# A change to a kernel

A Trainium2 kernel in raw Bass. Each change is traced through the code before it is run; then its result is given, and at the end why.

## The inputs

The reference program's inputs, by name, type and shape:

~~~text
x: float32 [8, 256, 128]
cond_64: float32 [8, 64]
mask_BxS_bf1: bool [8, 256]
L0_cond_g_norm: float32 [128]
L0_cond_Wq: float32 [128, 1024]
L0_cond_Wkv: float32 [128, 128]
L0_cond_q_scale: float32 [64]
L0_cond_k_scale: float32 [64]
L0_cond_null_attn_bias: float32 [16]
L0_cond_w0: float32 [1, 128]
L0_cond_b0: float32 [128]
L0_cond_g0: float32 [128]
L0_cond_w1: float32 [128, 128]
L0_cond_b1: float32 [128]
L0_cond_g1: float32 [128]
L0_cond_w2: float32 [128, 16]
L0_cond_b2: float32 [16]
L0_cond_Wout: float32 [1024, 128]
L0_cond_g_out: float32 [128]
L0_ffn_clip_x: float32 [1]
L0_ffn_clip_down: float32 [1]
L0_ffn_w_gate: float32 [352, 128]
L0_ffn_w_up: float32 [352, 128]
L0_ffn_w_down: float32 [128, 352]
~~~

## The kernel

This version passes the check below. Parts that the changes do not touch are left out, as marked.

~~~python
from contextlib import ExitStack
import concourse.bass as bass
from concourse import mybir
F32 = mybir.dt.float32
F32R = mybir.dt.float32r
BF16 = mybir.dt.bfloat16
I8 = mybir.dt.int8
I32 = mybir.dt.int32
U8 = mybir.dt.uint8
U16 = mybir.dt.uint16
ALU = mybir.AluOpType
ACT = mybir.ActivationFunctionType
AX = mybir.AxisListType
P = 128
B, N, C = 8, 256, 128
H, D = 16, 64
HP = H // 2
I = 352
IT = -(-I // P)
IL = I - (IT - 1) * P
SCALE = 8.0
EPS = 1e-5
QMAX = 127.0
ALL_KEYS = 0x0101
NEG = -1.0e38
KEYS1 = N + 2
KEYS0 = P + 2
KEYS = KEYS1 + KEYS0
BW = N + 1
TABW = N + P - 1
L_EXP, L_RECIP, L_NORM, L_TRANS, L_EVAC, L_VAL, L_OUT = 1, 2, 2, 5, 6, 8, 9
Q_FIRST = 4
Q_SQUARE, Q_POWER, Q_NORMALISE, Q_TRANS, Q_SPLIT = 1, 2, 3, 4, 5
NULLS = [(par, at, w) for par in range(2) for at, w in ((0, 1), (KEYS1 - 1, 2), (KEYS - 1, 1))]
FLUSH = 16
class Step:
    def __init__(self, b, parity, h, kind="loop"):
        self.b, self.parity, self.h, self.kind = b, parity, h, kind
        self.live = kind != "flush"
        self.next = (b + 1, 1 - parity) if kind in ("loop", "first") else None
        self.prev = (b - 1, 1 - parity) if kind != "first" else None
    def head(self, lag):
        h = self.h - lag
        if h >= 0:
            return (self.b * H + h, self.parity, h) if self.live else None
        return ((self.b - 1) * H + h + H, 1 - self.parity, h + H) if self.kind != "first" else None
    def quarter(self, lag):
        h = self.h - lag - Q_FIRST
        if h % 4 or not (self.next if h >= 0 else self.kind in ("loop", "last")):
            return None
        n, parity = self.next if h >= 0 else (self.b, self.parity)
        q = h % H // 4
        return 4 * n + q, q, parity
    def pair(self, lag):
        h = self.h - lag
        return self.b * HP + h // 2 if h >= 0 else (self.b - 1) * HP + (h + H) // 2
def held(eng, sem, value, passed):
    eng.wait_ge(sem, value)
    eng.sem_inc(passed, 1)
def over_batches(eng, step):
    for h in range(H):
        step(Step(0, 0, h, "first"))
    with eng.Fori(0, (B - 2) // 2) as i:
        for h in range(H):
            step(Step(2 * i + 1, 1, h))
        for h in range(H):
            step(Step(2 * i + 2, 0, h))
    for h in range(H):
        step(Step(B - 1, 1, h, "last"))
    for h in range(FLUSH):
        step(Step(B, 0, h, "flush"))
def build(nc, x, cond, mask, g_norm, Wq, Wkv, q_scale, k_scale, null_bias, w0, b0, g0, w1, b1, g1, w2, b2,
          Wout, g_out, clip_x, clip_down, w_gate, w_up, w_down, out):
    table_dram = nc.dram_tensor("relative_table", [H, TABW], F32, kind="Internal")
    with ExitStack() as ctx:
        def sb(name, shape, dt=F32):
            return ctx.enter_context(nc.sbuf_tensor(name, shape, dt))
        def sem(name):
            return ctx.enter_context(nc.semaphore(name))
# ... lines 80 to 88 left out
        X = sb("X", [P, 2 * B, C])
# ... lines 90 to 92 left out
        wkv = sb("wkv", [P, 2 * D])
        wout = sb("wout", [P, HP, C])
        gout = sb("gout", [P, 1])
        condk = sb("condk", [P, D])
# ... lines 97 to 99 left out
        vcol = sb("vcol", [P, 1])
        vnull = sb("vnull", [P, HP, H])
        unull = sb("unull", [H, C])
        nb = sb("nb", [P, H])
# ... lines 104 to 146 left out
        qn = sb("qn", [P, 8, D])
        qTh = [sb(f"qTh{i}", [P, HP, N], F32R) for i in range(2)]
        qTl = [sb(f"qTl{i}", [P, HP, N], F32R) for i in range(2)]
        score = sb("score", [P, 4, KEYS])
        negmax = sb("negmax", [P, 2, H, 2])
        rowsum = sb("rowsum", [P, 2, H, 2])
        rrow = sb("rrow", [P, 2, H, 2])
        pT = sb("pT", [P, 4, 3 * P])
        oT = sb("oT", [P, 2, HP, N])
        pnT = sb("pnT", [H, N])
        ost = sb("ost", [P, 2, 6])
# ... lines 158 to 183 left out
        bank = [ctx.enter_context(nc.psum_tensor(f"bank{i}", [P, 512], F32)) for i in range(8)]
        score_ps, trans_ps = bank[0:2], bank[2:4]
        val_ps, q_ps, qT_ps, misc = bank[4], bank[5], bank[6], bank[7]
        def y_out(s, t):
            return q_ps[:, 0:P] if t and s.kind == "flush" else misc[:, t * P:t * P + P]
        def null_out(s):
            return qT_ps[0:H, 0:N] if s.kind == "flush" else misc[0:H, N:2 * N]
        gate_ps, up_ps, down_ps = bank[0:3], bank[3:6], bank[6:8]
        q_ps0 = [bank[i] for i in (5, 2, 3, 4)]
# ... lines 193 to 201 left out
        null_v, null_p, null_t, null_a = sem("null_v"), sem("null_p"), sem("null_t"), sem("null_a")
        w_v, w_p, w_t, w_a, ffn_w = sem("w_v"), sem("w_p"), sem("w_t"), sem("w_a"), sem("ffn_w")
        x_stat, x_aggr, x_eps, x_rstd, x_norm = (sem(n) for n in ("x_stat", "x_aggr", "x_eps", "x_rstd", "x_norm"))
        xT_done, xT_ready, xT_low, kv_done, kv_ready = (sem(n) for n in (
# ... lines 206 to 213 left out
        s_done, scored, exped, inverted, normed = (sem(n) for n in (
            "s_done", "scored", "exped", "inverted", "normed"))
        pT_done, pT_ready, o_done, oT_ready = (sem(n) for n in ("pT_done", "pT_ready", "o_done", "oT_ready"))
        n_done, n_ready, y_done, y_stat, y_aggr, y_eps, y_rstd, y_norm, yT_done, yT_ready, y_max = (sem(n) for n in (
            "n_done", "n_ready", "y_done", "y_stat", "y_aggr", "y_eps", "y_rstd", "y_norm", "yT_done", "yT_ready",
            "y_max"))
        f_v, f_p, f_a, xq_ready, gu_done, gate_ready, h_ready, hmax_ready, hq_ready, down_done, res_ready = (
            sem(n) for n in ("f_v", "f_p", "f_a", "xq_ready", "gu_done", "gate_ready", "h_ready", "hmax_ready",
                             "hq_ready", "down_done", "res_ready"))
# ... lines 223 to 227 left out
        def row(v):
            return v.partition_broadcast(P)
        def col(v):
            return v.rearrange("(p a) -> p a", a=1)
# ... lines 232 to 264 left out
        def _(pool):
# ... lines 266 to 276 left out
            def power(src, dst, n, width, before, clamped, done, eps):
                before()
                if eps:
                    pool.tensor_scalar(src, src, EPS, 1.0, ALU.add, ALU.mult).then_inc(clamped, 1)
                else:
                    pool.tensor_scalar(src, src, 1e-24, None, ALU.max).then_inc(clamped, 1)
                pool.wait_ge(clamped, n + 1)
                pool.tensor_tensor(dst, src, neghalf[:, 0:width], ALU.pow).then_inc(done, 1)
            def x_power(n):
                power(mv[:, :, 1], rstd[:, :], n, 2, lambda: held(pool, x_aggr, 2 * (n + 1), pool_passed), x_eps, x_rstd, True)
            def k_power(n):
                power(kn2[:, :], rk[:, :], n, 2, lambda: held(pool, k_n2, 2 * (n + 1), pool_passed), k_clamp, k_rk, False)
            def q_power(c, q):
                power(qn2[:, q, :], rq[:, q, :], c, 8, lambda: held(pool, q_n2, c + 1, pool_passed), q_clamp, q_rq, False)
            def y_power(m):
                power(omv[:, :, 1], ors[:, :], m, 2, lambda: held(pool, y_aggr, 2 * (m + 1), pool_passed), y_eps, y_rstd, True)
            def mlp_power(layer):
                pool.wait_ge(mlp_v, 3 + 4 * layer)
                power(mmv[:, :, 1], mrs[:, :], 2 * layer, 2, lambda: None, mlp_p, mlp_p, True)
# ... lines 296 to 307 left out
            def step(s):
                if s.next and s.h == 5:
                    k_power(s.next[0])
                if quarter := s.quarter(Q_POWER):
                    c, q, _ = quarter
                    q_power(c, q)
                if head := s.head(L_NORM):
                    g, par, h = head
                    held(pool, inverted, g + 1, pool_passed)
                    for t, cols in ((1, slice(0, N + 1)), (0, slice(KEYS1, KEYS1 + P + 1))):
                        pool.tensor_scalar(prob[:, par, h, cols], prob[:, par, h, cols], rrow[:, par, h, t:t + 1],
                                           1.0, ALU.mult, ALU.mult).then_inc(normed, 1)
                if s.kind == "last" and s.h == 10:
                    pool.wait_ge(n_done, s.b)
                    pool.memset(wrow[:, 0:2, IT - 1, :], 0.0).then_inc(w_pad, 1)
                    pool.memset(wrow[:, 2, IT - 1, IL:P], 0.0).then_inc(w_pad, 1)
                if s.next and s.h == 0:
                    x_power(s.next[0])
                if s.prev and s.h == 12:
                    y_power(s.prev[0])
            over_batches(pool, step)
            def over_partitions(k):
                pool.wait_ge(f_v, 1 + 4 * k)
                pool.partition_all_reduce(gmax[:, k:k + 1], amax[:, k:k + 1], P,
                                          bass.bass_isa.ReduceOp.absmax).then_inc(f_p, 1)
            over_partitions(0)
            for k in range(4):
                pool.wait_ge(last_ready, 2 * (k + 1))
                pool.tensor_tensor(hT[:, IT - 1, 512 * k:512 * k + 512], last_gate[:, k % 2, :], last_up[:, k % 2, :],
                                   ALU.mult).then_inc(last_done, 1)
            over_partitions(1)
            for k in range(3):
                pool.wait_ge(scaled, k + 1)
                pool.tensor_tensor(res[:, 4 * k:4 * k + 4, :], res[:, 4 * k:4 * k + 4, :], X[:, 4 * k:4 * k + 4, :],
                                   ALU.add).then_inc(res_ready, 1)
        @block.scalar
        def _(act):
            for dst, src in ((w0b[:, :], row(w0[0])), (b0b[:, :], row(b0)), (g0b[:, :], row(g0))):
                act.dma_start(dst, src).then_inc(ld_mlp0, 16)
            act.dma_start(w1s[:, :], w1).then_inc(ld_w1, 16)
            def xT_evac(n, par):
                act.wait_ge(xT_done, n + 1)
                act.copy(xTh[par][:, :], misc[:, 0:N]).then_inc(xT_ready, 1)
                act.copy(xTr[:, :], misc[:, 0:N][:, ::-1]).then_inc(xT_ready, 1)
            def kv_evac(n):
                act.wait_ge(kv_done, n + 1)
                act.copy(kv[:, :, :], misc[:, N:2 * N].rearrange("p (t c) -> p t c", t=2)).then_inc(kv_ready, 1)
            def v_copy(n, par):
                if not isinstance(n, int) or n > 1:
                    act.wait_ge(o_done, HP * (n - 1))
                act.wait_ge(kv_ready, n + 1)
                act.copy(val[par][:, :, :], kv[:, :, D:2 * D]).then_inc(v_ready, 1)
            def kT_evac_hi(n, par):
                act.wait_ge(kT_done, n + 1)
                keysT = misc[:, :].rearrange("p (a k) -> p a k", a=2)
                act.copy(kTh[par][:, :, 1:N + 1], keysT).then_inc(kT_hi, 1)
                act.copy(kTh[par][:, :, KEYS1 + 1:KEYS1 + P + 1], keysT[:, :, P:N]).then_inc(kT_hi, 1)
            def q_square(c, ps):
                act.wait_ge(q_done, c + 1)
                act.wait_ge(q_n2, c) if not isinstance(c, int) or c > 0 else None
                act.activation(sq[:, :, :], ps[:, :].rearrange("p (h d) -> p h d", d=D), ACT.Square).then_inc(q_sq, 1)
            def qT_evac_hi(c, q, par):
                act.wait_ge(qT_done, c + 1)
                act.copy(qTh[par][:, 4 * (q // 2):4 * (q // 2) + 4, P * (q % 2):P * (q % 2) + P],
                         qT_ps[:, :].rearrange("p (k i) -> p k i", k=4)).then_inc(qT_hi, 1)
            def mlp_silu(layer, meanwhile):
                act.wait_ge(mlp_v, 5 + 4 * layer)
                act.activation(hid[:, :, :], hidn[:, :, :], ACT.Silu).then_inc(mlp_a, 1)
                meanwhile()
                act.wait_ge(mlp_t, 2 * layer + 1)
                act.copy(hidT[:, :], bank[0][:, 0:N]).then_inc(mlp_a, 1)
            act.wait_ge(consts, 2)
            act.activation(table_load[:, 0:1], neghalf[:, 0:1], ACT.Silu)
            mlp_silu(0, lambda: None)
            act.wait_ge(proj_ready, 2)
            act.copy(wqh[:, :], wq[:, :]).then_inc(wq_high, 1)
            xT_evac(0, 0)
            kv_evac(0)
            mlp_silu(1, lambda: q_square(0, q_ps0[0]))
            act.activation(table_load[:, 1:2], neghalf[:, 0:1], ACT.Exp)
            act.wait_ge(null_t, 1)
            for par, at, w in NULLS:
                act.copy(kTh[par][:, :, at:at + w],
                         misc[:, 0:2 * P].rearrange("p (a k) -> p a k", a=2)[:, :, 0:w]).then_inc(null_a, 1)
            q_square(1, q_ps0[1])
            kT_evac_hi(0, 0)
            v_copy(0, 0)
            for q in range(2):
                qT_evac_hi(q, q, 0)
                q_square(q + 2, q_ps0[q + 2])
            def ffn_weights(h):
                if h in (3, 4, 5):
                    k = h - 3
                    act.wait_ge(w_t, k + 1)
                    act.copy(wT[:, k, :, :], score_ps[k % 2][:, 0:IT * P].rearrange("p (t c) -> p t c", t=IT))\
                       .then_inc(w_a, 1)
                if h == 6:
                    act.wait_ge(w_t, 4)
                    act.copy(sdrow[:, :], score_ps[1][:, 0:C]).then_inc(w_a, 1)
            def step(s):
                if head := s.head(L_EVAC):
                    g, par, h = head
                    act.wait_ge(pT_done, g + 1)
                    pair = s.pair(L_EVAC)
                    if not isinstance(pair, int) or pair > 1:
                        act.wait_ge(o_done, pair - 1)
                    act.copy(pT[:, h % 4, :], trans_ps[h % 2][:, 0:3 * P]).then_inc(pT_ready, 1)
                if s.next:
                    n, par = s.next
                    if s.h == 3:
                        xT_evac(n, par)
                    if s.h == 4:
                        kv_evac(n)
                    if s.h == 8:
                        kT_evac_hi(n, par)
                    if s.h == 10:
                        v_copy(n, par)
                if quarter := s.quarter(Q_SQUARE):
                    q_square(quarter[0], q_ps)
                if quarter := s.quarter(Q_SPLIT):
                    qT_evac_hi(*quarter)
                if s.kind == "first":
                    if s.h in (2, 4):
                        q = 1 + s.h // 2
                        qT_evac_hi(q, q, 0)
                    if s.h == 14:
                        act.wait_ge(unull_done, 1)
                        act.copy(unull[:, :], misc[0:H, 0:C]).then_inc(unull_ready, 1)
                    if s.h == 15:
                        act.wait_ge(ld_misc, 16 * 5)
                        act.activation(sig[:, :], clips[:, :], ACT.Exp, scale=-1.0).then_inc(sig_exp, 1)
                if s.kind == "flush":
                    ffn_weights(s.h)
                if s.prev and s.h == 10:
                    m, _ = s.prev
                    act.wait_ge(n_done, m + 1)
                    act.copy(pnT[:, :], null_out(s)).then_inc(n_ready, 1)
                if head := s.head(L_EXP):
                    g, par, h = head
                    for t, cols in ((1, slice(0, N + 1)), (0, slice(KEYS1, KEYS1 + P + 1))):
                        act.wait_ge(scored, 2 * g + (1 if t else 2))
                        act.activation(prob[:, par, h, cols], score[:, h % 4, cols], ACT.Exp, scale=-1.0,
                                       bias=negmax[:, par, h, t:t + 1],
                                       accum_out=rowsum[:, par, h, t:t + 1]).then_inc(exped, 1)
            over_batches(act, step)
            act.activation(table_load[:, 2:3], neghalf[:, 0:1], ACT.Silu)
            for k in range(4):
                for f in range(IT):
                    n = k * (IT - 1) + f
                    act.wait_ge(gu_done, k * IT + f + 1)
                    if k + f == 0:
                        act.wait_ge(f_v, 4)
                    if f < IT - 1:
                        if n > 1:
                            act.wait_ge(h_ready, n - 1)
                        act.activation(gate[:, n % 2, :], gate_ps[f][:, :], ACT.Silu,
                                       scale=sgu[:, 0, f:f + 1]).then_inc(gate_ready, 1)
                    else:
                        if k > 1:
                            act.wait_ge(last_done, k - 1)
                        if k < 2:
# ... lines 469 to 480 left out
        def _(pe):
            def xT_make(n):
                pe.wait_ge(x_norm, 2 * (n + 1))
                for t in range(2):
                    last = pe.transpose(misc[:, t * P:t * P + P], xn[:, t, :], ident[:, :])
                last.then_inc(xT_done, 1)
            def kv_make(n):
                pe.wait_ge(xT_ready, 2 * (n + 1))
                for t in range(2):
                    last = pe.matmul(misc[:, N + t * P:N + t * P + P], xTr[:, t * P:t * P + P], wkv[:, :],
                                     start=True, stop=True)
                last.then_inc(kv_done, 1)
            def kT_make(n):
                pe.wait_ge(kz_ready, n + 1)
                for a in range(2):
                    for t in range(2):
                        last = pe.transpose(misc[:, a * N + t * P:a * N + t * P + P], kz[:, t, a * P:a * P + P],
                                            ident[:, :])
                last.then_inc(kT_done, 1)
            def q_make(c, q, par, ps):
                if not isinstance(c, int) or c >= 4:
                    pe.wait_ge(q_norm, c)
                for xx, ww in ((xTh, wqh), (xTh, wql), (xTl, wqh)):
                    last = pe.matmul(ps[:, :], xx[par][:, P * (q % 2):P * (q % 2) + P],
                                     ww[:, 512 * (q // 2):512 * (q // 2) + 512], start=xx is xTh and ww is wqh,
                                     stop=xx is xTl)
                last.then_inc(q_done, 1)
            def qT_make(c):
                pe.wait_ge(q_norm, c + 1)
                if not isinstance(c, int) or c > 0:
                    pe.wait_ge(qT_lo, c)
                for k in range(4):
                    last = pe.transpose(qT_ps[:, k * P:k * P + P], qn[:, 2 * k:2 * k + 2, :].rearrange("p a d -> p (a d)"),
                                        ident[:, :])
                last.then_inc(qT_done, 1)
            def mlp_turn(layer):
                pe.wait_ge(mlp_a, 2 * layer + 1)
                for t in range(2):
                    last = pe.transpose(bank[0][:, t * P:t * P + P], hid[:, t, :], ident[:, :])
                last.then_inc(mlp_t, 1)
                pe.wait_ge(mlp_a, 2 * layer + 2)
            pe.wait_ge(consts, 3)
            pe.wait_ge(ld_w1, 16)
            mlp_turn(0)
            for t in range(2):
                last = pe.matmul(bank[1][:, t * P:t * P + P], hidT[:, t * P:t * P + P], w1s[:, :], start=True, stop=True)
            last.then_inc(mlp_t, 1)
            xT_make(0)
            pe.wait_ge(proj_ready, 1)
            kv_make(0)
            pe.wait_ge(wq_low, 1)
            pe.wait_ge(xT_low, 1)
            q_make(0, 0, 0, q_ps0[0])
            pe.wait_ge(kv_ready, 1)
            pe.wait_ge(null_v, 2)
            for a in range(2):
                last = pe.transpose(misc[:, a * P:a * P + P], kz[:, 0, a * P:a * P + P], ident[:, :])
            last.then_inc(null_t, 1)
            mlp_turn(1)
            pe.wait_ge(ld_mlp, 16 * 4)
            pe.matmul(bank[1][0:H, 0:N], w2s[:, :], hidT[:, :], start=True, stop=True).then_inc(mlp_t, 1)
            q_make(1, 1, 0, q_ps0[1])
            pe.wait_ge(null_v, 2 + len(NULLS))
            kT_make(0)
            q_make(2, 2, 0, q_ps0[2])
            qT_make(0)
            q_make(3, 3, 0, q_ps0[3])
            pe.wait_ge(mask_ready, 1)
            least = pe.value_load(mask_min[:, :])
            qT_make(1)
            pe.wait_ge(mlp_v, 11)
            def ffn_weights(h):
                if h in (2, 3, 4):
                    k = h - 2
                    pe.wait_ge(w_v, 5 + k)
                    pe.wait_ge(scored, 2 * B * H)
                    if k > 1:
                        pe.wait_ge(w_a, k - 1)
                    for t in range(IT):
                        last = pe.matmul(score_ps[k % 2][:, t * P:t * P + P], wintb[:, k, t, :], identb[:, :],
                                         start=True, stop=True)
                    last.then_inc(w_t, 1)
                if h == 5:
                    pe.wait_ge(w_a, 2)
                    pe.wait_ge(w_v, 8)
                    pe.matmul(score_ps[1][:, 0:C], wrow[:, 2, 0, :], ident[:, :], start=True, stop=True).then_inc(w_t, 1)
            def null_output():
                pe.wait_ge(kT_lo, 4)
                pe.wait_ge(vnull_ready, 2)
                pe.wait_ge(ld_wout, 16)
                for k in range(HP):
                    last = pe.matmul(misc[0:H, 0:C], vnull[:, k, :], wout[:, k, :], start=k == 0, stop=k == HP - 1)
                last.then_inc(unull_done, 1)
            def step(s, masked):
                if s.live:
                    g = s.b * H + s.h
                    ps = score_ps[s.h % 2]
                    k, a = s.h // 2, s.h % 2
                    if s.h == 0:
                        pe.wait_ge(kT_lo, 2 * (s.b + 1))
                        pe.wait_ge(qT_lo, 4 * s.b + 2)
                    if s.h == HP:
                        pe.wait_ge(qT_lo, 4 * s.b + 4)
                    if not isinstance(g, int) or g > 1:
                        pe.wait_ge(scored, 2 * g - 2)
                    if masked:
                        pe.matmul(ps[:, 0:KEYS], ones_row[:, :], mrow[:, s.b, :], start=True, stop=True)
                    for t, c0, c1 in ((1, 0, KEYS1), (0, KEYS1, KEYS)):
                        for qq, kk in ((qTh, kTh), (qTh, kTl), (qTl, kTh)):
                            last = pe.matmul(ps[:, c0:c1], qq[s.parity][:, k, t * P:t * P + P],
                                             kk[s.parity][:, a, c0:c1], start=not masked and qq is qTh and kk is kTh,
                                             stop=qq is qTl,
                                             skip_group_check=True)
                    last.then_inc(s_done, 1)
                if s.next and s.h == 3:
                    n, _ = s.next
                    if not isinstance(n, int):
                        pe.wait_ge(yT_ready, n - 1)
                    xT_make(n)
                if s.prev and s.h == 15:
                    pe.wait_ge(y_norm, 2 * (s.prev[0] + 1))
                    for t in range(2):
                        last = pe.transpose(misc[:, t * P:t * P + P], yn[:, t, :], ident[:, :])
                    last.then_inc(yT_done, 1)
                if head := s.head(L_TRANS):
                    g, par, h = head
                    pe.wait_ge(normed, 2 * g + 2)
                    if not isinstance(g, int) or g > 1:
                        pe.wait_ge(pT_ready, g - 1)
                    for k, c0 in enumerate((KEYS1 + 1, P + 1, 1)):
                        last = pe.transpose(trans_ps[h % 2][:, k * P:k * P + P], prob[:, par, h, c0:c0 + P], ident[:, :])
                    last.then_inc(pT_done, 1)
                if s.h % 2 and (head := s.head(L_VAL)):
                    g, par, h = head
                    pe.wait_ge(pT_ready, g + 1)
                    if h == 1:
                        pe.wait_ge(v_ready, (s.b if s.h >= L_VAL else s.b - 1) + 1)
                    pair = s.pair(L_VAL)
                    if not isinstance(pair, int) or pair > 0:
                        pe.wait_ge(oT_ready, pair)
                    for blk, c0, c1, i0 in ((1, 0, N, 0), (0, N, N + P, P)):
                        for a in range(2):
                            last = pe.matmul(val_ps[a * D:a * D + D, i0:N], val[par][:, blk, :],
                                             pT[:, (h - 1 + a) % 4, c0:c1], start=blk == 1, stop=blk == 0,
                                             skip_group_check=True)
                    last.then_inc(o_done, 1)
                if s.kind == "first":
                    if s.h in (1, 3):
                        qT_make(2 + s.h // 2)
                    if s.h == 12:
                        null_output()
                    if s.h == 15:
                        pe.wait_ge(unull_ready, 1)
                if s.kind == "flush":
                    ffn_weights(s.h)
                if s.next:
                    n, par = s.next
                    if s.h == 3:
                        kv_make(n)
                    if s.h == 7:
                        kT_make(n)
                if quarter := s.quarter(0):
                    if quarter[1] == 0:
                        pe.wait_ge(xT_low, s.next[0] + 1)
                    q_make(*quarter, q_ps)
                if quarter := s.quarter(Q_TRANS):
                    qT_make(quarter[0])
                if s.prev:
                    m, par = s.prev
                    def y_products(t, pairs):
                        for k in pairs:
                            pe.matmul(y_out(s, t), oT[:, par, k, t * P:t * P + P], wout[:, k, :],
                                      start=k == 0, stop=False, skip_group_check=True)
                    def y_null(t):
                        pe.matmul(y_out(s, t), pnT[:, t * P:t * P + P], unull[:, :], start=False, stop=True,
                                  skip_group_check=True).then_inc(y_done, 1)
                    if s.h == 9:
                        if s.next:
                            pe.wait_ge(kT_lo, 2 * (s.b + 2))
                        elif s.live:
                            pe.wait_ge(yT_ready, m + 1)
                        for t, at in ((0, KEYS1), (1, 0)):
                            last = pe.transpose(null_out(s)[:, t * P:t * P + P], prob[:, par, :, at], ident[:, :])
                        last.then_inc(n_done, 1)
                    if s.live and s.h in (10, 11):
                        t = s.h - 10
                        if t == 0:
                            pe.wait_ge(n_ready, m + 1)
                            pe.wait_ge(oT_ready, HP * (m + 1))
                        y_products(t, range(HP))
                        y_null(t)
                    if not s.live and s.h in (1, 3, 5, 7, 9):
                        if s.h == 1:
                            pe.wait_ge(yT_ready, m + 1)
                        k = (s.h + 5) // 2
                        pe.wait_ge(oT_ready, HP * m + k + 1)
                        for t in range(2):
                            y_products(t, range(k + 1) if s.h == 1 else (k,))
                    if not s.live and s.h == 10:
                        pe.wait_ge(n_ready, m + 1)
                        y_null(0)
                        y_null(1)
            with pe.If(least != ALL_KEYS):
                pe.wait_ge(mask_ready, 4)
                over_batches(pe, lambda s: step(s, True))
            with pe.Else():
                over_batches(pe, lambda s: step(s, False))
            for k in range(4):
                pe.wait_ge(xq_ready, k + 1)
                for f in range(IT):
                    n = k * IT + f
                    if k and f == IT - 1:
                        pe.wait_ge(last_ready, 2 * k)
                    elif k:
                        pe.wait_ge(h_ready, (k - 1) * (IT - 1) + f + 1)
                    pe.matmul(gate_ps[f][:, :], wT[:, 0, f, :], xqb[:, 512 * k:512 * k + 512], start=True, stop=True)
                    pe.matmul(up_ps[f][:, :], wT[:, 1, f, :], xqb[:, 512 * k:512 * k + 512],
                              start=True, stop=True).then_inc(gu_done, 1)
            for k in range(4):
                pe.wait_ge(hq_ready, IT * (k + 1))
                if k > 1:
                    pe.wait_ge(scaled, k - 1)
                for j in range(4):
                    i0 = (4 * k + j) * P
                    for f in range(IT):
                        last = pe.matmul(down_ps[k % 2][:, j * P:j * P + P], hqb[:, f, i0:i0 + P], wT[:, 2, f, :],
                                         start=f == 0, stop=f == IT - 1)
                last.then_inc(down_done, 1)
        @block.vector
        def _(dve):
            def x_stats(n):
                for t in range(2):
                    dve.bn_stats(stat[:, t, :], X[:, 2 * n + t, :]).then_inc(x_stat, 1)
                held(dve, x_stat, 2 * (n + 1), dve_passed)
                for t in range(2):
                    dve.bn_aggr(mv[:, t, :], stat[:, t, :]).then_inc(x_aggr, 1)
            def x_normalise(n):
                dve.wait_ge(x_rstd, n + 1)
                dve.wait_ge(x_aggr, 2 * (n + 1))
                for t in range(2):
                    dve.tensor_scalar(xn[:, t, :], X[:, 2 * n + t, :], mv[:, t, 0:1], rstd[:, t:t + 1],
                                      ALU.subtract, ALU.mult).then_inc(x_norm, 1)
            def xT_split_low(n, par):
                dve.wait_ge(xT_ready, 2 * (n + 1))
                dve.tensor_tensor(xTl[par][:, :], xTr[:, ::-1], xTh[par][:, :].bitcast(F32),
                                  ALU.subtract).then_inc(xT_low, 1)
            def k_norm2(n):
                dve.wait_ge(kv_ready, n + 1)
                for t in range(2):
                    dve.tensor_tensor_reduce(ksq[:, t, :], kv[:, t, 0:D], kv[:, t, 0:D], 1.0, 0.0,
                                             ALU.mult, ALU.add, kn2[:, t:t + 1]).then_inc(k_n2, 1)
            def k_scale_out(src, t):
                dst = kz[:, t, :].rearrange("p (a r) -> p a r", r=D)[:, 0::3, :]
                return dve.scalar_tensor_tensor(dst, src.unsqueeze(1).broadcast_to([P, 2, D]), rk[:, t:t + 1],
                                                qks[:, :].unsqueeze(1).broadcast_to([P, 2, D]), ALU.mult, ALU.mult)
            def k_normalise(n):
                dve.wait_ge(k_rk, n + 1)
                for t in range(2):
                    last = k_scale_out(kv[:, t, 0:D], t)
                last.then_inc(kz_ready, 1)
            def kT_evac_lo(n, par):
                dve.wait_ge(kT_hi, 2 * (n + 1))
                keysT = misc[:, :].rearrange("p (a k) -> p a k", a=2)
                for c0, k0, w in ((1, 0, N), (KEYS1 + 1, P, P)):
                    dve.tensor_tensor(kTl[par][:, :, c0:c0 + w], keysT[:, :, k0:k0 + w],
                                      kTh[par][:, :, c0:c0 + w].bitcast(F32), ALU.subtract).then_inc(kT_lo, 1)
            def q_norm2(c, q):
                dve.wait_ge(q_sq, c + 1)
                dve.tensor_reduce(qn2[:, q, :], sq[:, :, :], AX.X, ALU.add).then_inc(q_n2, 1)
            def q_normalise(c, q, ps):
                dve.wait_ge(q_rq, c + 1)
                if not isinstance(c, int) or c > 0:
                    dve.wait_ge(qT_done, c)
                dve.tensor_tensor(qn[:, :, :], ps[:, :].rearrange("p (h d) -> p h d", d=D),
                                  rq[:, q, :].unsqueeze(2).broadcast_to([P, 8, D]), ALU.mult).then_inc(q_norm, 1)
            def qT_evac_lo(c, q, par):
                dve.wait_ge(qT_hi, c + 1)
                dst = (slice(None), slice(4 * (q // 2), 4 * (q // 2) + 4), slice(P * (q % 2), P * (q % 2) + P))
                dve.tensor_tensor(qTl[par][dst], qT_ps[:, :].rearrange("p (k i) -> p k i", k=4),
                                  qTh[par][dst].bitcast(F32), ALU.subtract).then_inc(qT_lo, 1)
# ... lines 761 to 786 left out
            def mask_least():
                dve.wait_ge(ld_rows, 16 * 2)
                dve.tensor_reduce(mask_min[:, :], mask_u[:, :].bitcast(U16), AX.X, ALU.min).then_inc(mask_ready, 1)
# ... lines 790 to 802 left out
            def q_operands():
                dve.wait_ge(wq_high, 1)
                dve.tensor_tensor(wql[:, :], wq[:, :], wqh[:, :].bitcast(F32), ALU.subtract).then_inc(wq_low, 1)
                xT_split_low(0, 0)
# ... lines 807 to 836 left out
            dve.tensor_scalar(mrow[0:1, :, 1:N + 1], mask_v[:, :, ::-1], 1.0, -NEG, ALU.subtract,
                              ALU.mult).then_inc(mask_ready, 1)
            def ffn_weights(h):
                if h == 0:
                    dve.wait_ge(ld_ffn, 16 * 5)
                    dve.tensor_reduce(wmax[:, 0:2, :], wrow[:, 0:2, :, :], AX.X, ALU.max,
                                      apply_absolute_value=True).then_inc(w_v, 1)
                if h == 1:
                    dve.tensor_reduce(wmax[:, 2, 0:1], wrow[:, 2, :, :].rearrange("p t c -> p (t c)"), AX.X, ALU.max,
                                      apply_absolute_value=True).then_inc(w_v, 1)
                    dve.wait_ge(w_v, 4)
                    dve.tensor_copy(wmax[:, 2, 1:IT], wmax[:, 2, 0:1].broadcast_to([P, IT - 1])).then_inc(ffn_w, 1)
                    dve.wait_ge(ffn_w, 1)
                    dve.tensor_scalar(wsc[:, :, :], wmax[:, :, :], 1.0 / QMAX, 1e-30, ALU.mult,
                                      ALU.max).then_inc(ffn_w, 1)
                    dve.wait_ge(ffn_w, 2)
                    dve.reciprocal(winv[:, :, :], wsc[:, :, :]).then_inc(ffn_w, 1)
                if h in (2, 3, 4):
                    k = h - 2
                    dve.wait_ge(ffn_w, 3)
                    dve.tensor_tensor(wint[:, k, :, :], wrow[:, k, :, :],
                                      winv[:, k, :].unsqueeze(2).broadcast_to([P, IT, P]), ALU.mult).then_inc(ffn_w, 1)
                    dve.wait_ge(ffn_w, 4 + k)
                    dve.tensor_copy(wintb[:, k, :, :], wint[:, k, :, :]).then_inc(w_v, 1)
                if h == 4:
                    dve.tensor_copy(wrow[:, 2, 0, :], wsc[:, 2, 0:1].broadcast_to([P, P])).then_inc(w_v, 1)
            def null_values():
                dve.wait_ge(ld_misc, 16 * 5)
                dve.wait_ge(consts, 8)
                for a in range(2):
                    dst = vnull[a * D:a * D + D, :, :].rearrange("p k h -> p (k h)")[:, a::H + 2]
                    dve.tensor_copy(dst, vcol[a * D:a * D + D, 0:1].broadcast_to([D, HP])).then_inc(vnull_ready, 1)
            dve.wait_ge(w_p, 1)
            def step(s):
                if s.h % 2 == 0 and (head := s.head(L_OUT)):
                    g, par, h = head
                    pair = s.pair(L_OUT)
                    dve.wait_ge(o_done, pair + 1)
                    dve.tensor_copy(oT[:, par, h // 2, :], val_ps[:, 0:N]).then_inc(oT_ready, 1)
                if s.live:
                    g = s.b * H + s.h
                    if s.kind == "first" and s.h % 4 == 0:
                        dve.wait_ge(ld_bias[s.h // 4], 16)
                    held(dve, s_done, g + 1, dve_passed)
                    ps, par, slot = score_ps[s.h % 2], s.parity, s.h % 4
                    for t, c0, w in ((1, 0, N + 1), (0, KEYS1, P + 1)):
                        dve.tensor_tensor_reduce(score[:, slot, c0:c0 + w], ps[:, c0:c0 + w], bias[:, s.h, 0:w],
                                                 -1.0, -3.0 * NEG, ALU.add, ALU.min,
                                                 negmax[:, par, s.h, t:t + 1]).then_inc(scored, 1)
                if head := s.head(L_RECIP):
                    g, par, h = head
                    dve.wait_ge(exped, 2 * g + 2)
                    dve.reciprocal(rrow[:, par, h, :], rowsum[:, par, h, :]).then_inc(inverted, 1)
                if s.next:
                    n, _ = s.next
                    if s.h == 0:
                        if s.kind == "first":
                            dve.wait_ge(ld_x, 16)
                        x_stats(n)
                    if s.h == 1:
                        x_normalise(n)
                    if s.h == 3:
                        xT_split_low(n, 1 - s.parity)
                    if s.h == 6:
                        k_normalise(n)
                if s.prev:
                    m, _ = s.prev
                    if s.h == 12:
                        dve.wait_ge(y_done, 2 * (m + 1))
                        for t in range(2):
                            dve.bn_stats(ost[:, t, :], y_out(s, t)).then_inc(y_stat, 1)
                        held(dve, y_stat, 2 * (m + 1), dve_passed)
                        for t in range(2):
                            dve.bn_aggr(omv[:, t, :], ost[:, t, :]).then_inc(y_aggr, 1)
                    if s.h == 13:
                        dve.wait_ge(y_rstd, m + 1)
                        for t in range(2):
                            dve.tensor_scalar(yn[:, t, :], y_out(s, t), omv[:, t, 0:1], ors[:, t:t + 1],
                                              ALU.subtract, ALU.mult).then_inc(y_norm, 1)
                if s.next:
                    n, par = s.next
                    if s.h == 4:
                        k_norm2(n)
                    if s.h == 8:
                        kT_evac_lo(n, par)
                if quarter := s.quarter(Q_SQUARE):
                    c, q, _ = quarter
                    q_norm2(c, q)
                if quarter := s.quarter(Q_NORMALISE):
                    c, q, _ = quarter
                    q_normalise(c, q, q_ps)
                if quarter := s.quarter(Q_SPLIT):
                    qT_evac_lo(*quarter)
                if s.kind == "first":
                    if s.h in (0, 1):
                        q_normalise(2 + s.h, 2 + s.h, q_ps0[2 + s.h])
                    if s.h in (2, 5):
                        q = 2 + s.h // 5
                        qT_evac_lo(q, q, 0)
                    if s.h == 8:
                        null_values()
                if (s.kind == "last" and s.h >= 14) or (s.kind == "flush" and s.h < 3):
                    ffn_weights(s.h - 14 if s.live else s.h + 2)
                if s.prev:
                    m, _ = s.prev
                    if s.h == 15:
                        dve.wait_ge(yT_done, m + 1)
                        dve.tensor_scalar(yT[:, bass.ds(m * N, N)], misc[:, 0:N], gout[:, 0:1], None, ALU.mult)\
                           .then_inc(yT_ready, 1)
                        dve.wait_ge(yT_ready, m + 2)
                        dve.tensor_reduce(ymax[:, bass.ds(m, 1)], yT[:, bass.ds(m * N, N)], AX.X, ALU.max,
                                          apply_absolute_value=True).then_inc(y_max, 1)
            over_batches(dve, step)
            def scales(k):
                dve.wait_ge(f_p, k + 1)
                dve.scalar_tensor_tensor(asc[:, k:k + 1], sig[:, k:k + 1], 1.0 / QMAX, gmax[:, k:k + 1], ALU.mult,
                                         ALU.mult).then_inc(f_v, 1)
                dve.wait_ge(f_v, 2 + 4 * k)
                dve.reciprocal(ainv[:, k:k + 1], asc[:, k:k + 1]).then_inc(f_v, 1)
                dve.wait_ge(f_v, 3 + 4 * k)
            def h_absmax(k, f):
                if f == IT - 1:
                    dve.wait_ge(last_done, k + 1)
                else:
                    dve.wait_ge(h_ready, k * (IT - 1) + f + 1)
                dve.tensor_reduce(hmax[:, k * IT + f:k * IT + f + 1], hT[:, f, 512 * k:512 * k + 512], AX.X, ALU.max,
                                  apply_absolute_value=True).then_inc(hmax_ready, 1)
            dve.wait_ge(sig_exp, 1)
            dve.tensor_scalar(sig[:, :], sig[:, :], 1.0, None, ALU.add).then_inc(ffn_w, 1)
            dve.wait_ge(ffn_w, 7)
            dve.reciprocal(sig[:, :], sig[:, :]).then_inc(ffn_w, 1)
            dve.wait_ge(y_max, B)
            dve.tensor_reduce(amax[:, 0:1], ymax[:, :], AX.X, ALU.max).then_inc(f_v, 1)
            scales(0)
            dve.tensor_scalar(sgu[:, :, :], wsc[:, 0:2, :], asc[:, 0:1], None, ALU.mult).then_inc(f_v, 1)
            for k in range(4):
                cols = slice(512 * k, 512 * k + 512)
                dve.tensor_scalar(xq[:, cols], yT[:, cols], ainv[:, 0:1], None, ALU.mult).then_inc(x8, 1)
                if k < 2:
                    dve.wait_ge(x8, k + 1)
                    dve.tensor_copy(xqb[:, cols], xq[:, cols]).then_inc(xq_ready, 1)
            for k in range(4):
                for f in range(IT - 1):
                    n = k * (IT - 1) + f
                    dve.wait_ge(gate_ready, n + 1)
                    dve.scalar_tensor_tensor(hT[:, f, 512 * k:512 * k + 512], up_ps[f][:, :], sgu[:, 1, f:f + 1],
                                             gate[:, n % 2, :], ALU.mult, ALU.mult).then_inc(h_ready, 1)
                    if f:
                        h_absmax(k, f - 1)
                h_absmax(k, IT - 2)
                if k:
                    h_absmax(k - 1, IT - 1)
            h_absmax(3, IT - 1)
            dve.wait_ge(hmax_ready, 4 * IT)
            dve.tensor_reduce(amax[:, 1:2], hmax[:, :], AX.X, ALU.max).then_inc(f_v, 1)
            scales(1)
            def h_quantise(k):
                for f in range(IT):
                    cols = slice(512 * k, 512 * k + 512)
                    dve.tensor_scalar(hq[:, f, cols], hT[:, f, cols], ainv[:, 1:2], None, ALU.mult).then_inc(h8, 1)
            def down_scale(k):
                dve.wait_ge(down_done, k + 1)
                dve.tensor_tensor(res[:, 4 * k:4 * k + 4, :], down_ps[k % 2][:, :].rearrange("p (j c) -> p j c", j=4),
                                  sds[:, :].unsqueeze(1).broadcast_to([P, 4, C]), ALU.mult).then_inc(scaled, 1)
            h_quantise(0)
            dve.tensor_scalar(sds[:, :], sdrow[:, :], asc[:, 1:2], None, ALU.mult).then_inc(f_v, 1)
            h_quantise(1)
# ... lines 1004 to 1011 left out
_INS = ['x', 'cond_64', 'mask_BxS_bf1', 'L0_cond_g_norm', 'L0_cond_Wq', 'L0_cond_Wkv', 'L0_cond_q_scale',
# ... lines 1013 to 1015 left out
_OUTS = [((B, N, C), 'float32')]
def kernel(**inputs):
# ... lines 1018 to 1023 left out
    for name in _INS:
        a = _np.ascontiguousarray(inputs[name])
        arrays[f"in_{name}_dram"] = a
        args.append(nc.dram_tensor(f"in_{name}_dram", a.shape, _mybir.dt.from_np(a.dtype), kind="ExternalInput").ap())
    for i, (shape, dtype) in enumerate(_OUTS):
        dt = _mybir.dt.from_np(_np.dtype(dtype))
        args.append(nc.dram_tensor(f"out_{i}_dram", shape, dt, kind="ExternalOutput").ap())
# ... lines 1031 to 1035 left out
~~~

## The check

Each version is built for the chip and then run in the instruction-level simulator with its race detector on. The run must end, and the outputs must be finite and agree with the reference within bounds. A version can fail by a data race, a semaphore race, a deadlock, NaN or inf, wrong values, a read of memory that it has not written, or a refusal by the build. The simulator fills memory that was never written with NaN and refuses most reads of bytes that still belong to an earlier tile.

## Change 1, to the kernel above

~~~diff
--- before.py
+++ after.py
@@ -396,12 +396,12 @@
                 qT_evac_hi(q, q, 0)
                 q_square(q + 2, q_ps0[q + 2])
             def ffn_weights(h):
-                if h in (3, 4, 5):
-                    k = h - 3
+                if h in (11, 12, 13):
+                    k = h - 11
                     act.wait_ge(w_t, k + 1)
                     act.copy(wT[:, k, :, :], score_ps[k % 2][:, 0:IT * P].rearrange("p (t c) -> p t c", t=IT))\
                        .then_inc(w_a, 1)
-                if h == 6:
+                if h == 14:
                     act.wait_ge(w_t, 4)
                     act.copy(sdrow[:, :], score_ps[1][:, 0:C]).then_inc(w_a, 1)
             def step(s):
@@ -550,8 +550,8 @@
             qT_make(1)
             pe.wait_ge(mlp_v, 11)
             def ffn_weights(h):
-                if h in (2, 3, 4):
-                    k = h - 2
+                if h in (10, 11, 12):
+                    k = h - 10
                     pe.wait_ge(w_v, 5 + k)
                     pe.wait_ge(scored, 2 * B * H)
                     if k > 1:
@@ -560,7 +560,7 @@
                         last = pe.matmul(score_ps[k % 2][:, t * P:t * P + P], wintb[:, k, t, :], identb[:, :],
                                          start=True, stop=True)
                     last.then_inc(w_t, 1)
-                if h == 5:
+                if h == 13:
                     pe.wait_ge(w_a, 2)
                     pe.wait_ge(w_v, 8)
                     pe.matmul(score_ps[1][:, 0:C], wrow[:, 2, 0, :], ident[:, :], start=True, stop=True).then_inc(w_t, 1)
@@ -669,13 +669,13 @@
                             pe.wait_ge(oT_ready, HP * (m + 1))
                         y_products(t, range(HP))
                         y_null(t)
-                    if not s.live and s.h in (1, 3, 5, 7, 9):
+                    if not s.live and s.h in (1, 2, 3, 5, 7, 9):
                         if s.h == 1:
                             pe.wait_ge(yT_ready, m + 1)
-                        k = (s.h + 5) // 2
-                        pe.wait_ge(oT_ready, HP * m + k + 1)
+                        pairs = {1: (0, 1), 2: (2, 3)}.get(s.h, ((s.h + 5) // 2,))
+                        pe.wait_ge(oT_ready, HP * m + pairs[-1] + 1)
                         for t in range(2):
-                            y_products(t, range(k + 1) if s.h == 1 else (k,))
+                            y_products(t, pairs)
                     if not s.live and s.h == 10:
                         pe.wait_ge(n_ready, m + 1)
                         y_null(0)
@@ -685,6 +685,7 @@
                 over_batches(pe, lambda s: step(s, True))
             with pe.Else():
                 over_batches(pe, lambda s: step(s, False))
+            pe.wait_ge(w_a, 4)
             for k in range(4):
                 pe.wait_ge(xq_ready, k + 1)
                 for f in range(IT):
@@ -935,8 +936,8 @@
                         qT_evac_lo(q, q, 0)
                     if s.h == 8:
                         null_values()
-                if (s.kind == "last" and s.h >= 14) or (s.kind == "flush" and s.h < 3):
-                    ffn_weights(s.h - 14 if s.live else s.h + 2)
+                if (s.kind == "last" and s.h == 14) or (s.kind == "flush" and s.h in (1, 3, 5, 7)):
+                    ffn_weights(0 if s.live else (s.h + 1) // 2)
                 if s.prev:
                     m, _ = s.prev
                     if s.h == 15:
~~~

### Trace

1. Hunks in order.
   - ACT `ffn_weights`: flush slots 3,4,5,6 become 11,12,13,14. It touches `wT`, `sdrow`, `score_ps` (banks 0 and 1), `w_t`, `w_a`.
   - PE `ffn_weights`: slots 2,3,4 become 10,11,12, and 5 becomes 13. It touches banks 0 and 1, `wintb`, `wrow`, `w_v`, `w_a`, `w_t`.
   - PE flush products: slot 2 is added and slot 1 shrinks. They touch `oT`, `wout`, `misc`, `q_ps`, `oT_ready`.
   - PE: a new `pe.wait_ge(w_a, 4)` after the If/Else.
   - DVE `ffn_weights`: argument 0 stays at "last" slot 14, while 1 to 4 go to flush slots 1,3,5,7.

2. Is each stage still emitted exactly once? `FLUSH = 16`, so flush slots are 0 to 15. ACT gets k=0,1,2 at 11,12,13 and `sdrow` at 14. PE gets k=0,1,2 at 10,11,12 and the scale product at 13. DVE maps 1,3,5,7 through `(s.h + 1) // 2` to 1,2,3,4, and "last" slot 14 gives 0. Nothing is lost or doubled.

3. Do the counts on `w_v` still work? Stage 1 waits `w_v` 4 after two increments, so the count before stage 0 is 2 (its source is in left-out lines). Stage 0 makes 3, stage 1 makes 4, stages 2 and 3 make 5 and 6, and stage 4 makes 7 and then 8. PE waits 5, 6, 7 and 8. `ffn_w` runs 1,2,3 in stage 1, then 4,5,6, and `sig` makes 7 before `dve.wait_ge(ffn_w, 7)`. The DVE order of these increments is as before, so each wait keeps its meaning.

4. Can DVE block in the new slots? At "last" slot 14 it waits `ld_ffn`, unchanged; whatever orders the `wrow` loads and pads is partly left out. Stages 1 to 4 wait only on `w_v` and `ffn_w`, which DVE itself raises just before. Between them, even flush slots 0 to 8 run `dve.wait_ge(o_done, pair + 1)` for pairs 3 to 7 of batch 7. Pair 4 at flush 2 comes from PE flush 1, and pair 7 at flush 8 from PE flush 7. Does PE need a DVE stage that comes later? Its first `w_v` wait is at slot 10, after all of those `o_done` increments. No cycle arises here.

5. PE products in the flush, with m=7 and HP=8.
   - Slot 1: pairs (0,1), wait `oT_ready` 58.
   - Slot 2: (2,3), wait 60.
   - Slots 3,5,7,9: `(s.h + 5) // 2` gives 4,5,6,7, with waits 61,62,63,64.
   
   Each of 0 to 7 is used once. The dictionary default is computed for slots 1 and 2 also but is not used. Pair 3 is evacuated at DVE flush 0 (`s.head(9)` gives head 7), and its `o_done` came from PE "last" slot 15; pair 4 is evacuated at flush 2 from PE flush 1. So the waits of slots 2 and 3 can be met.

6. Is the accumulation still sound? Only k=0 has `start`, in slot 1: t=0 into `misc[:, 0:P]`, t=1 into `q_ps`. By the Trainium skill's PSUM page a starting matmul clears the written bits of its whole bank in its quadrants, so a second start in bank 7 or 5 before slot 10 would break the sum. The other starting writes of slots 2 to 10 go to `trans_ps`, `val_ps`, `null_out` in `qT_ps` (bank 6), and banks 0 and 1. Slot 10's `y_null` closes both groups with `start=False`. The sums remain intact. Slot 1 retains `pe.wait_ge(yT_ready, m + 1)`, which guards the earlier readers of `misc`.

7. Deadlock around slot 10. PE slot 9 raises `n_done` to 8. ACT slot 10 waits 8, copies `pnT`, and raises `n_ready`. PE slot 10 first runs `ffn_weights(10)`: `w_v` 5 from DVE flush 3, and `scored` 256 from the last live head; it increments `w_t` to 1. Then it waits `n_ready` 8. ACT's `n_ready` is at slot 10 and its first `w_t` wait at slot 11, so neither blocks the other. ACT's order within slot 10 also places no weight work ahead of it.

8. Slots 11 to 14. PE 11 writes bank 1, no `w_a` wait, `w_t` 2. PE 12 waits `w_a` 1, from ACT 11, which waits `w_t` 1. PE 13 waits `w_a` 2, from ACT 12, which waits `w_t` 2. ACT 13 waits 3 and ACT 14 waits 4, which PE 12 and 13 deliver. All waits point backwards.
   Meanwhile DVE 12 waits `y_done` 16, raised in PE 10, Pool does `y_power`, DVE 13 raises `y_norm`, and PE 15 waits 16. Pool and DVE need nothing from slots 11 to 14 for that.

9. Bank conflicts on 0 and 1. First write: `scored` 256 shows that DVE has finished its reads of both banks. The k=2 write to bank 0 follows ACT's k=0 copy through `w_a` 1; the scale write to bank 1 follows ACT's k=1 copy through `w_a` 2. ACT reads after the matching `w_t`, attached to the last matmul. The PSUM page's rule that two engines must not meet in a bank and quadrant is respected.

10. After the loop, could gate matmuls hit banks 0 and 1 while ACT reads them? `gate_ps` is `bank[0:3]`. Before the change, ACT's copies at slots 3 to 6 preceded ACT's `n_ready` at slot 10, on which PE waited. With the copies moved past slot 10 that chain no longer covers them. The new `pe.wait_ge(w_a, 4)` does: exactly four ACT increments exist, three `wT` and one `sdrow`, so the value is reached only with all done. It stands after both branches, so the masked and unmasked runs both have it. It also covers PE's reads of `wT[:, 0]`, `wT[:, 1]` and later `wT[:, 2]`.

11. Is DVE's read of `sdrow` in `sds` still after ACT 14? DVE passes `gate_ready` before it, and PE only makes the gates after `w_a` 4, so `gu_done`, `gate_ready` carry the order.
    For `wintb` and `wrow[:, 2, 0, :]`: PE reads them by slot 13, and DVE's `yT` step waits `yT_done`, on a transpose issued at PE 15. The TensorE page states that matmuls complete in program order, so anything DVE writes after that step follows PE's weight reads.

12. Could `wint`, `wintb`, `wT` or `sdrow` share bytes with something else? Their declarations are left out. Moving a write later can only help against older users. Later users in DVE's tail follow step 11; an unseen overlay is not guessed at. `wsc`, used by `sgu` and stage 4, is still written in stage 1 before both.

13. Neighbours and operand kinds. No operand, dtype, shape or engine of any instruction changes, and no buffer grows. The DVE write of `wrow[:, 2, 0, :]` in stage 4 still follows `dve.wait_ge(ffn_w, 4 + k)` at 6, which shows that the multiply reading `wrow[:, 2]` is complete.

14. Weighing: counts, accumulation groups, slot order and bank reuse all close. The riskiest access is the gate matmul into banks 0 and 1 after ACT's late copies; `pe.wait_ge(w_a, 4)` closes it. The remaining risk is in unseen overlays or waits. The forecast is that the version will pass.

Verdict before the run: it passes the check (chance of passing: 91 in 100).

### Result

The version passed the check.

## Why change 1 passed

A near version failed with a data race:

~~~text
PsumBankConflict: PSUM bank conflict (core 0): PE WRITE(bank0) and the earlier Activation READ(bank0) both use PSUM bank 0, partitions 0-31, and nothing orders them: the earlier instruction is Activation instruction #526 and engine PE is only synchronized with Activation instructions through #525.
Prior Instruction I-1610 : ACT TensorCopy wait:S[w_t]>=3 out=[dt.bfloat16@wT_set+768:[[1152, 128], [1, 384]]] in=[dt.float32@bank0_set:[[512, 128], [1, 384]]]  update:S[w_a]++1
[cut]
~~~

From that version to this one:

~~~diff
--- before.py
+++ after.py
@@ -686,4 +686,5 @@
             with pe.Else():
                 over_batches(pe, lambda s: step(s, False))
+            pe.wait_ge(w_a, 4)
             for k in range(4):
                 pe.wait_ge(xq_ready, k + 1)
~~~

The riskiest place is the hand-over of banks 0 and 1 to the final gate matmuls. The change moves ACT's weight copies to flush slots 11 to 14. Before it, they stood at slots 3 to 6, ahead of ACT's `n_ready` increment at slot 10, and `pe.wait_ge(n_ready, m + 1)` ordered PE behind them. That cover is now gone. PE's remaining waits inside the loop reach `w_a` 2, just before the scale product; the first `xq_ready` increment, for which the first gate matmul waits, comes from DVE work that needs neither the k=2 copy nor the `sdrow` copy.

`pe.wait_ge(w_a, 4)` restores the order: the printed code raises `w_a` four times, three for `wT` and once for `sdrow`, so the value means that all four reads are complete.

The near version differs by that one line. Its message names an Activation read of bank 0 waiting `w_t` 3 and writing `wT_set+768`, which is the k=2 copy, #526. PE was synchronised only through #525, likely the k=1 copy that `w_a` 2 covers. The PE write is not printed; it is likely the first gate matmul, into `gate_ps[0]`, bank 0.

The PSUM page gives the deciding rule: two engines must not use one bank and quadrant at once. The message reports that conflict as unordered. A chip run of the near version is not run.

The trace in hindsight. Step 10 decided it: it saw that the `n_ready` chain "no longer covers them" and closed the gap with the new wait, the line whose absence made the near version fail. Recounted: `oT_ready` 58, 60, 61 to 64; `scored` 256; `w_v` 5 to 8; `w_t` 1 to 4; all agree with the code. One slip is found: step 6 lists bank 1 among the starting writes of slots 2 to 10, but in those slots the weight products write only bank 0, at slot 10, and bank 1 is first written at slot 11; its conclusion about banks 5 and 7 stands. Steps 3 and 4 rested partly on left-out lines for the sources of the first two `w_v` increments and for the `wrow` loads, and step 12 left unseen overlays open. The pass settles, for the simulator, that those hide no fault it detects.

To carry over. When an engine's PSUM reads are moved past a semaphore increment that happened to order them before another engine's later writes to the same bank, check that a wait covering all the moved reads stands before those writes.
